# A change to a kernel

A Trainium2 kernel in raw Bass. Each change is traced through the code before it is run; then its result is given, and at the end why.

## The inputs

From the reference program:

~~~python
kernel_name = 'mk_decoder_preln_d1_seqx_r4_8a57bb'
~~~

The reference program's inputs, by name, type and shape:

~~~text
x: float32 [8, 100, 512]
ctx_2048: float32 [8, 361, 512]
L0_attn_w_qkv: float32 [1536, 512]
L0_attn_b_qkv: float32 [1536]
L0_attn_w_out: float32 [512, 512]
L0_attn_b_out: float32 [512]
L0_xattn_Wq: float32 [512, 512]
L0_xattn_bq: float32 [512]
L0_xattn_Wk: float32 [512, 512]
L0_xattn_bk: float32 [512]
L0_xattn_Wv: float32 [512, 512]
L0_xattn_bv: float32 [512]
L0_xattn_Wo: float32 [512, 512]
L0_xattn_bo: float32 [512]
L0_ffn_gate_w: float32 [8, 512]
L0_ffn_gate_b: float32 [8]
L0_ffn_W1: float32 [8, 256, 512]
L0_ffn_W2: float32 [8, 512, 256]
L0_ffn_W3: float32 [8, 256, 512]
L0_ffn_Ws1: float32 [256, 512]
L0_ffn_Ws2: float32 [512, 256]
L0_ffn_Ws3: float32 [256, 512]
~~~

## The kernel

This version passes the check below. Parts that the changes do not touch are left out, as marked.

~~~python
import concourse.bass as bass
from concourse import mybir
from contextlib import ExitStack
def decoder_layer(nc, x_d, ctx_d, wqk_d, wv_d, wout_d, bqk_d, bv_d, bout_d,
                  xwq_d, xwk_d, xwv_d, xwo_d, xbq_d, xbk_d, xbv_d, xbo_d,
                  gw_d, gb_d, iota_d, tri_d, w13_d, w2_d, out_d):
    F32 = mybir.dt.float32
    F32R = mybir.dt.float32r
    U32 = mybir.dt.uint32
    I32 = mybir.dt.int32
    ALU = mybir.AluOpType
    ACT = mybir.ActivationFunctionType
    AX = mybir.AxisListType
    B, T, D = 8, 100, 512
    S = 361
    SP = S + 1
    KD = D // 128
    NG = 4
    HD = 32
    NE = 8
    FI = 256
    NR = 128
    NT = (2 * B * T - NE) // NR + NE
    SCALE = float(HD) ** -0.5
    MASKED = -1.0e30
    EPS = 1e-5
    KEYS = [128, 128, S - 256]
    NSELF = B * NG
    PASSES = ((0, 0), (1, 0), (0, 1))
    ctx = ExitStack()
    with ctx:
        cursor = [(nc.sbuf_base + 31) // 32 * 32]
        def at(name, shape, dt, offset):
            return nc.alloc_sbuf_tensor_at(name, shape, dt, offset=offset)
# ... lines 35 to 39 left out
        def sb(name, shape, dt=F32):
            t = at(name, shape, dt, cursor[0])
            cursor[0] += size(shape)
            return t
        def sem(name):
            return ctx.enter_context(nc.semaphore(name))
        x = sb("x_res", [T, B, D])
        x_end = cursor[0]
        v = [sb(f"v_{h}", [128, 2, 3, D], F32R) for h in ("hi", "lo")]
        probs_at = cursor[0]
        P = sb("probs", [T, 4, SP])
        pt_at = cursor[0]
# ... lines 52 to 68 stand in the diff
        xbk = sb("xbk", [128, 4])
        xbv = sb("xbv", [128, 4])
        st = sb("bnst", [T, B, 6])
        mv = sb("meanvar", [T, B, 2])
        ve = sb("vareps", [T, B])
        sd = sb("sdev", [T, B])
        r0 = sb("rstd0", [T, B])
        t1 = sb("newt1", [T, B])
        t2 = sb("newt2", [T, B])
        t3 = sb("newt3", [T, B])
        rstd = sb("rstd", [T, B])
# ... lines 80 to 84 left out
        wqk = [sb(f"wqk_{h}", [128, 8, KD, 128], F32R) for h in ("hi", "lo")]
        wv = [sb(f"wv_{h}", [128, KD, D], F32R) for h in ("hi", "lo")]
        wout = [sb(f"wout_{h}", [128, KD, D], F32R) for h in ("hi", "lo")]
# ... lines 88 to 94 left out
        a_wqk = common_end
# ... lines 96 to 106 left out
        def region(start, end):
            where = [start]
            def put(name, shape, dt=F32):
                t = at(name, shape, dt, where[0])
                where[0] += size(shape)
                assert where[0] <= end, (name, where[0], end)
                return t
# ... lines 114 to 153 stand in the diff
        over = tiny("over", [T, NE, NE])
        slot_u = tiny("slot_u", [T, 2, B], U32)
        tmap = tiny("tmap", [1, NT, NE])
        tmapf = tiny("tmapf", [1, NT])
        tmapc = tiny("tmapc", [1, NT])
# ... lines 159 to 161 left out
        scores4 = ctx.enter_context(nc.psum_tensor("scores4", [128, 4, 512], F32))
        more = [ctx.enter_context(nc.psum_tensor(f"bank{i}", [128, 512], F32)) for i in range(4, 8)]
        bank = [scores4[:, i, :] for i in range(4)] + [m[:, :] for m in more]
# ... lines 165 to 170 left out
        gate_in = sem("gate_in")
# ... lines 172 to 178 left out
        var_ok = sem("var_ok")
        ln_ok = sem("ln_ok")
        sdev_ok = sem("sdev_ok")
        xn_ok = sem("xn_ok")
# ... lines 183 to 186 left out
        unit_out = sem("unit_out")
        scores_ok = sem("scores_ok")
        negmax_ok = sem("negmax_ok")
        exp_ok = sem("exp_ok")
# ... lines 191 to 197 left out
        packed = [sem(f"packed{i}") for i in range(2)]
        kpacked = [sem(f"kpacked{i}") for i in range(2)]
        q_stored = [sem(f"q_stored{i}") for i in range(2)]
# ... lines 201 to 209 stand in the diff
        sel_ok = sem("sel_ok")
        cum_mm = sem("cum_mm")
        slots_ok = sem("slots_ok")
        tmap_ok = sem("tmap_ok")
        scattered = sem("scattered")
        sraw_in = sem("sraw_in")
        s_hi = sem("s_hi")
        s_lo = sem("s_lo")
# ... lines 218 to 222 left out
        sdn_mm = sem("sdn_mm")
        sdn_out = sem("sdn_out")
# ... lines 225 to 247 left out
        units, unit_at = [], {}
        def add(*us):
            for u in us:
                unit_at[u] = len(units)
                units.append(u)
            return list(us)
# ... lines 254 to 271 left out
        boundary = add(("O", B - 1, 0))
# ... lines 273 to 276 left out
        for n in range(NSELF + 1):
            b, g = divmod(n, 4)
            a, bb = [], []
            if b + 1 < B:
                a = [("K", b + 1, g)]
                if g < 3:
# ... lines 283 to 295 stand in the diff
            prev_user.append(seen.get(k))
            seen[k] = i
            ubank.append(k)
        hi_units = [u for u in units if u[0] not in ("O", "XO")]
        hi_at = {u: i for i, u in enumerate(hi_units)}
        x_units = [u for u in units if u[0] in ("X", "X2", "X3")]
# ... lines 302 to 305 left out
        def piece(key, src, cols, hi, lo, waits):
            piece_at[key] = len(pieces)
            pieces.append((src, cols, hi, lo, waits))
# ... lines 309 to 341 left out
        def unit_io(u):
            kind, a, b = u
# ... lines 344 to 354 left out
            if kind == "K":
                return bk[:, 0:SP], [y[:, b // 2, b % 2, :] for y in knat], xbk[:, b:b + 1]
            if kind == "V":
                return bk[0:T, :], [y[0:T, a % 2, b, :] for y in v], None
# ... lines 359 to 365 stand in the diff
            return scores4[0:T, :, 0:S]
        def whole(i):
            raw = araw[:, i, :]
# ... lines 369 to 376 left out
        def _(sp):
# ... lines 378 to 388 left out
            for p in range(QP):
                if p >= 2:
                    sp.wait_ge(scores_ok, 8 * (p - 1))
                for dst, half, m0_ in ((pq[p % 2], (0, 1, 0), 0), (pk[p % 2], (0, 0, 1), 4)):
                    sp.wait_ge(unit_out, unit_at[("QK", p, m0_ + 3)] + 1)
# ... lines 394 to 397 left out
            for p in range(QP):
                sp.wait_ge(unit_out, unit_at[("Q", p, 3)] + 1)
# ... lines 400 to 403 left out
            def load_q(b):
                for r, h in enumerate((0, 1, 0)):
                    sp.dma_start(qp[32 * r:32 * r + 32, b % 2, :, :, :].rearrange("p j m t -> p j (m t)").bitcast(F32),
                                 qs_d[h][:, b, :, :].rearrange("(j d) m t -> d j (m t)", d=32)).then_inc(q_loaded[b % 2], 16)
            for par in range(2):
# ... lines 409 to 414 stand in the diff
                    if b > 0:
                        sp.wait_ge(scores_ok, NSELF + 4 * (b - 1) + 2 * h + 2)
                    for r, half in enumerate((0, 0, 1)):
                        for j in range(4):
                            sp.dma_start(kp[32 * r:32 * r + 32, j, 2 * h:2 * h + 2, :].bitcast(F32),
                                         knat[half][32 * j:32 * j + 32, h, :, :].bitcast(F32)).then_inc(kpacked[h], 16)
                if b + 1 < B:
                    load_q(b + 1) if b == 0 else None
                    if b > 0:
# ... lines 424 to 437 stand in the diff
                sp.dma_start(raw13[i][:, :, :, :].rearrange("p k i f -> p (k i f)"), w13_f[bass.ds(e * 128, 128), :]).then_inc(raw13_in[i], 16)
            def load_down(e, i):
                sp.dma_start(raw2[i][:, :, :].rearrange("p k n -> p (k n)"), w2_f[bass.ds(e * 128, 128), :]).then_inc(raw2_in[i], 16)
# ... lines 441 to 447 stand in the diff
                load_down(e, i)
            sp.wait_ge(scattered, 16 * 2 * B)
# ... lines 450 to 466 left out
        def _(pool):
            k = [0]
            def own(ins):
                k[0] += 1
                ins.then_inc(pool_step, 1)
                pool.wait_ge(pool_step, k[0])
            own(nc.gpsimd.memset(ident[:, :], 0.0))
            own(nc.gpsimd.affine_select(out=ident[:, :], in_=ident[:, :], compare_op=ALU.not_equal, fill=1.0,
                                        base=0, pattern=[[-1, 128]], channel_multiplier=1))
            own(nc.gpsimd.memset(maskf[:, :, :], 0.0))
            nc.gpsimd.affine_select(out=maskf[:, :, :], in_=maskf[:, :, :], compare_op=ALU.is_ge, fill=MASKED,
                                    base=0, pattern=[[0, 4], [-1, T]], channel_multiplier=1).then_inc(ident_ok, 1)
# ... lines 479 to 482 left out
            def load(i):
                src, cols, hi, lo, waits = pieces[i]
                pool.dma_start(stage[:, i % 2, 0:cols], src).then_inc(stage_in[i % 2], 16)
            load(0)
            for i, (src, cols, hi, lo, waits) in enumerate(pieces):
# ... lines 488 to 502 left out
                if len(hi.shape) == 4:
                    raw = raw.rearrange("p (a b c) -> p a b c", a=hi.shape[1], b=hi.shape[2])
                else:
                    raw = raw.rearrange("p (a b) -> p a b", a=hi.shape[1])
                own(nc.gpsimd.tensor_copy(hi, raw))
# ... lines 508 to 515 stand in the diff
                for c in range(2):
                    nc.gpsimd.indirect_dma_start(
                        out=xs_d, out_offset=bass.IndirectOffsetOnAxis(ap=slot_u[:, c, b:b + 1], axis=0),
                        in_=xn3[:, b, :], in_offset=None).then_inc(scattered, 16)
            def w2_low(j, i):
                pool.wait_ge(w2_hi, j + 1)
                nc.gpsimd.tensor_tensor(w2[i][1][:, :, :], raw2[i][:, :, :], w2[i][0][:, :, :], ALU.subtract).then_inc(w2_lo, 1)
# ... lines 523 to 530 left out
            for i in range(2):
                pool.wait_ge(y_stored[i], 16 * (NT // 2))
            pool.wait_ge(sdn_mm, B)
            for b in range(B):
                for c in range(2):
# ... lines 536 to 538 left out
                    nc.gpsimd.indirect_dma_start(
                        out=gath[i][:, :], out_offset=None, in_=ys_d,
# ... lines 541 to 546 stand in the diff
            act.dma_start(xbo[:, :], xbo_d.broadcast_to([T, D])).then_inc(const_in, 16)
            def std():
                act.wait_ge(var_ok, std.n + 1)
                std.n += 1
                nc.scalar.activation(sd[:, :], ve[:, :], ACT.Ln).then_inc(ln_ok, 1)
                act.wait_ge(ln_ok, std.n)
                nc.scalar.activation(r0[:, :], sd[:, :], ACT.Exp, scale=-0.5).then_inc(sdev_ok, 1)
            std.n = 0
            def unit_high(u):
                kind, a, b = u
                if kind in ("O", "XO"):
                    return
                i = unit_at[u]
                act.wait_ge(unit_mm, i + 1)
                src, dst, bias = unit_io(u)
                if kind == "QK" and a >= 1:
                    act.wait_ge(packed[(a - 1) % 2], 16 * 24 * ((a - 1) // 2 + 1))
                if kind == "V" and a >= 2:
                    act.wait_ge(pv_ok, 8 * (a - 1))
                if kind == "Q" and a >= 2:
                    act.wait_ge(q_stored[a % 2], 64 * (a // 2))
                if kind == "K" and a >= 1:
                    act.wait_ge(kpacked[b // 2], 16 * 12 * a)
                if kind == "XV":
                    act.wait_ge(pv_ok, NSELF + 4 * (a - 1))
                if bias is None:
                    nc.scalar.activation(dst[0], src, ACT.Copy).then_inc(unit_hi, 1)
                else:
                    nc.scalar.activation(dst[0], src, ACT.Identity, bias=bias).then_inc(unit_hi, 1)
# ... lines 576 to 585 left out
            def exps(n):
# ... lines 587 to 589 left out
                for j in range(4):
                    src = score_ap(n)[:, j, :]
                    last = nc.scalar.activation(P[:, j, 0:src.shape[-1]], src, ACT.Exp, bias=nb[:, j:j + 1],
                                                scale=SCALE, accum_out=rs[:, n % 2, j:j + 1])
                last.then_inc(exp_ok, 1)
            def heads_out(n):
# ... lines 596 to 599 left out
                    act.wait_ge(o_split, n // NG)
                for j in range(4):
# ... lines 602 to 607 stand in the diff
                raw, halves = whole(i)
                nc.scalar.activation(halves[0], raw, ACT.Copy).then_inc(split_hi, 1)
# ... lines 610 to 612 left out
            for first, slots in ((0, self_slots), (NSELF, cross_slots)):
                for s, (ua, ub) in enumerate(slots):
# ... lines 615 to 617 left out
                    for u in ua:
                        unit_high(u)
                    if s > 0 and nchunks(n - 1) > 2:
                        tail_high(n - 1, [2])
                    if s < NSELF:
# ... lines 623 to 640 stand in the diff
                half, it = divmod(c, 2)
                act.wait_ge(sup_mm, c + 1)
                if c >= 2:
                    act.wait_ge(sh_ok, c - 1)
                nc.scalar.activation(sg[:, c % 2, :], bank[2 * (c % 2)][:, 0:4 * T], ACT.Silu).then_inc(ssilu, 1)
                act.wait_ge(sh_ok, c + 1)
                nc.scalar.activation(hS[0][:, it, 4 * T * half:4 * T * (half + 1)], hf[:, c % 2, :], ACT.Copy).then_inc(sh_hi, 1)
            def w13_high(i, turn):
                act.wait_ge(raw13_in[i], 16 * turn)
                nc.scalar.activation(w13[i][0][:, :, :], raw13[i][:, :, :, :].rearrange("p k i f -> p k (i f)"),
                                     ACT.Copy).then_inc(w13_hi, 1)
            def rows_high(j):
                act.wait_ge(xt_mm, j + 1)
                nc.scalar.activation(xgT[0][:, :, :], bank[2][:, :].rearrange("p (k t) -> p k t", k=KD), ACT.Copy).then_inc(xt_hi, 1)
# ... lines 655 to 664 left out
            def step(i, first=False, second=False, last=False):
                for par in range(2):
# ... lines 667 to 678 left out
                    nc.scalar.activation(hTt[0][:, :, :], bank[3][:, 0:FI].rearrange("p (k t) -> p k t", k=2),
                                         ACT.Copy).then_inc(ht_hi, 1)
# ... lines 681 to 689 left out
        def _(dve):
            k = [0]
            def own(ins):
# ... lines 693 to 717 stand in the diff
            def unit_low(u):
                kind, a, b = u
                i = unit_at[u]
                if kind in ("O", "XO"):
                    dve.wait_ge(unit_mm, i + 1)
                    dve.wait_ge(bias_added, a + 1 + (B if kind == "XO" else 0))
                    nc.vector.tensor_tensor(x[:, a, :], bank[ubank[i]][0:T, :], x[:, a, :], ALU.add).then_inc(unit_out, 1)
                    return
                src, dst, bias = unit_io(u)
                dve.wait_ge(unit_hi, hi_at[u] + 1)
                if bias is None:
                    nc.vector.tensor_tensor(dst[1], src, dst[0], ALU.subtract).then_inc(unit_out, 1)
                else:
# ... lines 731 to 737 stand in the diff
                own(nc.vector.tensor_reduce(mx[:, :], score_ap(n), AX.X, ALU.max))
                if n > 0:
                    dve.wait_ge(exp_ok, n)
                nc.vector.tensor_scalar(nb[:, :], mx[:, :], -SCALE, None, ALU.mult).then_inc(negmax_ok, 1)
            def tail_low(n, chunks):
                for c in chunks:
# ... lines 744 to 746 left out
                    nc.vector.tensor_tensor(PT[1][0:kc, c, :], bank[4 + ci % 2][0:kc, 0:4 * T], PT[0][0:kc, c, :],
                                            ALU.subtract).then_inc(pt_lo, 1)
            def norm_probs(n):
                dve.wait_ge(exp_ok, n + 1)
# ... lines 751 to 755 left out
            def heads_split(n):
                b = n // NG
                dve.wait_ge(o_out, n + 1)
                if b > 0:
                    prev = ("O", b - 1, 0) if b <= B else ("XO", b - 1 - B, 0)
# ... lines 761 to 768 stand in the diff
            nc.vector.tensor_copy(identr[:, :], ident[0:T, 0:T])
            nc.vector.tensor_copy(maskr[:, :, :], maskf[:, :, :]).then_inc(consts_ok, 1)
            nc.vector.memset(zeros[:, :], 0.0).then_inc(zero_made, 1)
            for i in range(8):
                dve.wait_ge(split_hi, i + 1)
                raw, halves = whole(i)
                nc.vector.tensor_tensor(halves[1], raw, halves[0], ALU.subtract).then_inc(split_lo, 1)
# ... lines 776 to 778 left out
            for first, slots in ((0, self_slots), (NSELF, cross_slots)):
                for s, (ua, ub) in enumerate(slots):
# ... lines 781 to 785 left out
                    for u in ua:
                        unit_low(u)
                    if s > 0 and nchunks(n - 1) > 2:
                        tail_low(n - 1, [2])
                    if s < NSELF:
# ... lines 791 to 822 stand in the diff
            iob = iota[:, 0:NE].unsqueeze(1).to_broadcast([T, B, NE])
            dve.wait_ge(router_mm, 1)
            lgp = bank[4][0:T, 0:B * NE].rearrange("p (b e) -> p b e", e=NE)
            own(v_.tensor_reduce(sm["gmx"][:, :], lgp, AX.X, ALU.max))
            v_.tensor_tensor(rt["lg"][:, :, :], lgp, wide(sm["gmx"][:, :]), ALU.subtract).then_inc(logits_ok, 1)
# ... lines 828 to 830 left out
            own(v_.tensor_tensor(rt["prob"][:, :, :], rt["sc"][:, :, :], wide(sm["grc"][:, :]), ALU.mult))
            own(v_.tensor_tensor(rt["bi"][:, :, :], rt["prob"][:, :, :],
                                 gbias[:, :].unsqueeze(1).to_broadcast([T, B, NE]), ALU.add))
            for src, top, lt, cand, ix, m in (("bi", "top0", "lt", "cand", "ix0", "m0"),
# ... lines 835 to 838 left out
                own(v_.tensor_reduce(sm[top][:, :], rt[src][:, :, :], AX.X, ALU.max))
                own(v_.tensor_tensor(rt[lt][:, :, :], rt[src][:, :, :], wide(sm[top][:, :]), ALU.is_lt))
                own(v_.scalar_tensor_tensor(rt[cand][:, :, :], rt[lt][:, :, :], float(NE), iob, ALU.mult, ALU.add))
                own(v_.tensor_reduce(sm[ix][:, :], rt[cand][:, :, :], AX.X, ALU.min))
# ... lines 843 to 877 stand in the diff
                dve.wait_ge(ssilu, c + 1)
                if c >= 2:
                    dve.wait_ge(sh_hi, c - 1)
                nc.vector.tensor_tensor(hf[:, c % 2, :], bank[2 * (c % 2) + 1][:, 0:4 * T], sg[:, c % 2, :],
                                        ALU.mult).then_inc(sh_ok, 1)
                dve.wait_ge(sh_hi, c + 1)
                span = slice(4 * T * half, 4 * T * (half + 1))
                nc.vector.tensor_tensor(hS[1][:, it, span], hf[:, c % 2, :], hS[0][:, it, span], ALU.subtract).then_inc(sh_lo, 1)
            for b in range(B):
                dve.wait_ge(sdn_mm, b + 1)
                nc.vector.tensor_tensor(x[:, b, :], bank[4 + b % 3][0:T, :], x[:, b, :], ALU.add).then_inc(sdn_out, 1)
            def w13_low(j, i):
                dve.wait_ge(w13_hi, j + 1)
                nc.vector.tensor_tensor(w13[i][1][:, :, :], raw13[i][:, :, :, :].rearrange("p k i f -> p k (i f)"),
                                        w13[i][0][:, :, :], ALU.subtract).then_inc(w13_lo, 1)
            def w2_high(i, turn):
                dve.wait_ge(raw2_in[i], 16 * turn)
                nc.vector.tensor_copy(w2[i][0][:, :, :], raw2[i][:, :, :]).then_inc(w2_hi, 1)
            def rows_low(j):
                dve.wait_ge(xt_hi, j + 1)
                nc.vector.tensor_tensor(xgT[1][:, :, :], bank[2][:, :].rearrange("p (k t) -> p k t", k=KD), xgT[0][:, :, :],
                                        ALU.subtract).then_inc(xt_lo, 1)
# ... lines 900 to 923 left out
            for b in range(B):
                i = (2 * b) % 8
                dve.wait_ge(gathered[i], 16 * (b // 4 + 1))
                own(nc.vector.scalar_tensor_tensor(x[:, b, :], gath[i][:, :], sm["wt0"][:, b:b + 1], x[:, b, :], ALU.mult, ALU.add))
                dve.wait_ge(gathered[i + 1], 16 * (b // 4 + 1))
                nc.vector.scalar_tensor_tensor(x[:, b, :], gath[i + 1][:, :], sm["wt1"][:, b:b + 1], x[:, b, :],
                                               ALU.mult, ALU.add).then_inc(added, 1)
        @block.tensor
        def _(pe):
            def product(out, lhs, rhs, first=True, last=True):
                for t in range(product.tiles):
                    for i, (s, m) in enumerate(PASSES):
                        ins = nc.tensor.matmul(out, lhs(s, t), rhs(m, t), start=first and t == 0 and i == 0,
                                               stop=last and t == product.tiles - 1 and i == 2)
                return ins
            product.tiles = KD
            def unit(u):
                kind, a, b = u
                i = unit_at[u]
                bk = bank[ubank[i]]
                if prev_user[i] is not None:
# ... lines 945 to 952 stand in the diff
                        last = nc.tensor.transpose(bk[:, T * t:T * (t + 1)],
                                                   xn_tile(xn_at[u])[:, 128 * t:128 * (t + 1)],
                                                   ident[0:T, 0:T])
                elif kind == "QK":
                    pe.wait_ge(unit_out, unit_at[("X", a, 1)] + 1)
                    pe.wait_ge(split_lo, b // 2 + 1)
                    last = product(bk[:, 0:2 * T], lambda h, t: wqk[h][:, b, t, :], lambda h, t: xnT[h][:, t, :])
                elif kind == "V":
                    pe.wait_ge(unit_out, unit_at[("X", a, 1)] + 1)
                    pe.wait_ge(split_lo, 6)
                    last = product(bk[0:T, :], lambda h, t: xnT[h][:, t, T * b:T * (b + 1)], lambda h, t: wv[h][:, t, :])
                elif kind in ("O", "XO"):
                    w = wout if kind == "O" else xwo
                    pe.wait_ge(o_split, a + 1 + (B if kind == "XO" else 0))
                    if kind == "O":
                        pe.wait_ge(split_lo, 8)
                    else:
                        pe.wait_ge(late_split, piece_at[("wo", 1)] + 1)
                    last = product(bk[0:T, :], lambda h, t: oTs[h][:, t, :], lambda h, t: w[h][:, t, :])
                elif kind == "Q":
                    pe.wait_ge(unit_out, unit_at[("X2", a, 1)] + 1)
                    pe.wait_ge(late_split, piece_at[("wq", b // 2)] + 1)
                    last = product(bk[:, 0:2 * T], lambda h, t: xwq[h][:, b, t, :], lambda h, t: xnT[h][:, t, :])
                elif kind == "K":
                    pe.wait_ge(late_split, max(piece_at[("cx", a, 1)], piece_at[("wk", 1)]) + 1)
                    last = product(bk[:, 0:SP], lambda h, t: xwk[h][:, b, t, :], lambda h, t: cx[h][:, a % 2, t, :])
                elif kind == "XV":
                    pe.wait_ge(late_split, max(piece_at[("cx", a, 1)], piece_at[("wv", 1)]) + 1)
                    last = product(bk[0:KEYS[b], :], lambda h, t: cx[h][:, a % 2, t, 128 * b:128 * b + KEYS[b]],
                                   lambda h, t: xwv[h][:, t, :])
                last.then_inc(unit_mm, 1)
# ... lines 984 to 1019 left out
            def values(n):
# ... lines 1021 to 1023 left out
                buf, c0 = vslot(n)
# ... lines 1025 to 1040 left out
            for first, slots in ((0, self_slots), (NSELF, cross_slots)):
                for s, (ua, ub) in enumerate(slots):
# ... lines 1043 to 1055 left out
                    for u in ub:
                        unit(u)
                if first == 0:
                    for u in boundary:
# ... lines 1060 to 1091 stand in the diff
            for b in range(B):
                if b >= 3:
                    pe.wait_ge(sdn_out, b - 2)
                product(bank[4 + b % 3][0:T, :], lambda h, t: hS[h][:, t, T * b:T * (b + 1)],
                        lambda h, t: sw2[h][:, t, :]).then_inc(sdn_mm, 1)
# ... lines 1097 to 1178 left out
~~~

## The check

Each version is built for the chip and then run in the instruction-level simulator with its race detector on. The run must end, and the outputs must be finite and agree with the reference within bounds. A version can fail by a data race, a semaphore race, a deadlock, NaN or inf, wrong values, a read of memory that it has not written, or a refusal by the build. The simulator fills memory that was never written with NaN and refuses most reads of bytes that still belong to an earlier tile.

## Change 1, to the kernel above

~~~diff
--- before.py
+++ after.py
@@ -52,17 +52,19 @@
         PT = [sb(f"probsT_{h}", [128, 3, 4 * T], F32R) for h in ("hi", "lo")]
         oT = sb("oT", [128, NG, T])
         oTs = [sb(f"oT_{h}", [128, NG, T], F32R) for h in ("hi", "lo")]
+        stage = sb("stage", [128, 2, 1024])
+        nat_at = cursor[0]
         nat = [sb(f"nat_{h}", [128, 8, 2 * T], F32R) for h in ("hi", "lo")]
         xnT = [sb(f"xnT_{h}", [128, KD, 2 * T], F32R) for h in ("hi", "lo")]
         xn = sb("xn", [T, 2, D])
-        stage = sb("stage", [128, 2, 1024])
-        xn_end = cursor[0]
         bout = sb("bout_bc", [T, D])
+        identr = sb("identr", [T, T], F32R)
+        mask_at = cursor[0]
+        maskr = sb("maskr", [T, 4, T], F32R)
+        mask_end = cursor[0]
         xbo = sb("xbo_bc", [T, D])
         ident = sb("ident", [128, 128])
-        identr = sb("identr", [T, T], F32R)
         maskf = at("maskf", [T, 4, T], F32, probs_at)
-        maskr = sb("maskr", [T, 4, T], F32R)
         bqk = sb("bqk", [128, 8])
         bv = sb("bv", [128, 4])
         xbq = sb("xbq", [128, 4])
@@ -114,40 +116,45 @@
             return put
         early = region(a_wqk, a_wout)
         late = region(a_wout, nc.sbuf_usable_end)
-        low = region(x_end, xn_end)
+        low = region(x_end, nat_at)
+        over_mask = region(mask_at, mask_end)
+        fx_put = region(nat_at, mask_at)
+        fx = [fx_put(f"fx_{h}", [128, KD, B * T], F32R) for h in ("hi", "lo")]
         sw13 = [early(f"sw13_{h}", [128, KD, 2, FI], F32R) for h in ("hi", "lo")]
         sw2 = [early(f"sw2_{h}", [128, 2, D], F32R) for h in ("hi", "lo")]
-        raw13 = [early(f"raw13_{i}", [128, KD, 2, FI]) for i in range(2)]
+        raw13 = [None, early("raw13_1", [128, KD, 2, FI])]
+        raw13[0] = early("raw13_0", [128, KD, 2, FI])
         raw2 = [early(f"raw2_{i}", [128, 2, D]) for i in range(2)]
-        fx = [late(f"fx_{h}", [128, KD, B * T], F32R) for h in ("hi", "lo")]
+        xn_late = at("xn_late", [T, 2, D], F32, a_wqk + 16384 + 2 * 5792)
         hS = [late(f"hS_{h}", [128, 2, B * T], F32R) for h in ("hi", "lo")]
         w13 = [[None, None], [None, None]]
         w2 = [[None, None], [None, None]]
         w13[1] = [late(f"w13_1{h}", [128, KD, 2 * FI], F32R) for h in ("hi", "lo")]
         w2[1] = [late(f"w2_1{h}", [128, 2, D], F32R) for h in ("hi", "lo")]
+        xgT = [late(f"xgT_{h}", [128, KD, 128], F32R) for h in ("hi", "lo")]
+        hTt = [late(f"hTt_{h}", [128, 2, 128], F32R) for h in ("hi", "lo")]
+        sg = late("silu", [128, 2, 4 * T])
+        hf = late("hf", [128, 2, 4 * T])
+        xg = late("xg", [128, 2, D])
+        h_tile = late("h_tile", [128, 2, FI])
+        y_tile = late("y_tile", [128, 2, D])
+        s_tile = late("s_tile", [128, 2, FI])
+        lgT = late("logitsT", [NE, 7 * T])
         xn3 = low("xn3", [T, B, D])
         w13[0] = [low(f"w13_0{h}", [128, KD, 2 * FI], F32R) for h in ("hi", "lo")]
         w2[0] = [low(f"w2_0{h}", [128, 2, D], F32R) for h in ("hi", "lo")]
-        sg = low("silu", [128, 2, 4 * T])
-        hf = low("hf", [128, 2, 4 * T])
-        xg = low("xg", [128, 2, D])
-        h_tile = low("h_tile", [128, 2, FI])
-        y_tile = low("y_tile", [128, 2, D])
-        s_tile = low("s_tile", [128, 2, FI])
-        xgT = [late(f"xgT_{h}", [128, KD, 128], F32R) for h in ("hi", "lo")]
-        hTt = [late(f"hTt_{h}", [128, 2, 128], F32R) for h in ("hi", "lo")]
+        gw = over_mask("gw_raw", [128, KD, NE])
+        gwr = [over_mask(f"gw_{h}", [128, KD, NE], F32R) for h in ("hi", "lo")]
+        gbias = over_mask("gate_bias", [T, NE])
+        iota = over_mask("iota", [T, NT])
+        tri = over_mask("before", [T, NE, NE])
         tiny = low
-        gw = tiny("gw_raw", [128, KD, NE])
-        gwr = [tiny(f"gw_{h}", [128, KD, NE], F32R) for h in ("hi", "lo")]
-        gbias = tiny("gate_bias", [T, NE])
-        iota = tiny("iota", [T, NT])
-        tri = tiny("before", [T, NE, NE])
         rt = {n: tiny(n, [T, B, NE]) for n in ("lg", "sc", "prob", "bi", "lt", "cand", "m0", "bi2", "lt2", "cand2",
-                                               "m1", "pre", "rank", "slots", "ms0", "ms1", "mw0", "mw1", "below")}
+                                               "m1", "slots", "ms0", "ms1", "mw0", "mw1", "below")}
         selr = tiny("selected", [T, B, NE], F32R)
-        beforer = tiny("before_r", [T, T], F32R)
+        beforer = tiny("before_r", [T, 128], F32R)
         onesr = tiny("ones_r", [T, 128], F32R)
-        trif = tiny("before_f", [T, T])
+        trif = tiny("before_f", [T, 128])
         onesf = tiny("ones_f", [T, 128])
         sm = {n: tiny(n, [T, B]) for n in ("gmx", "gsm", "grc", "top0", "ix0", "top1", "ix1", "count", "ntile",
                                            "tstart", "tend", "s0f", "s1f", "wt0", "wt1")}
@@ -201,9 +208,13 @@
         q_loaded = [sem(f"q_loaded{i}") for i in range(2)]
         late_split = sem("late_split")
         zero_made = sem("zero_made")
+        xn3_ok = sem("xn3_ok")
         tri_made = sem("tri_made")
         zero_in = sem("zero_in")
         route_c = sem("route_c")
+        gate_mm = sem("gate_mm")
+        gate_out = sem("gate_out")
+        tri_ok = sem("tri_ok")
         router_mm = sem("router_mm")
         logits_ok = sem("logits_ok")
         gexp = sem("gexp")
@@ -283,13 +294,15 @@
                     bb = [("XV", b + 1, g)]
             if g == 3 and b > 0:
                 bb = bb + [("XO", b - 1, 0)]
+            if g == 0 and b > 1:
+                bb = bb + [("X3", b - 2, 0)]
             cross_slots.append((add(*a), add(*bb)))
         last_o = add(("XO", B - 1, 0))
-        ffn_x = add(*[("X3", b, 0) for b in range(B)])
+        last_x = add(("X3", B - 1, 0))
         first_cross = unit_at[("K", 1, 0)]
         ubank, prev_user, seen = [], [], {}
         for i, u in enumerate(units):
-            if i < first_cross or u[0] == "X3":
+            if i < first_cross:
                 k = J3[i % 3]
             else:
                 k = 7
@@ -359,7 +372,13 @@
             if kind == "XV":
                 return bk[0:KEYS[b], :], [y[0:KEYS[b], a % 2, b, :] for y in v], None
         def xn_tile(i):
-            return xn[:, i % 2, :] if i < 2 * B else xn3[:, i - 2 * B, :]
+            return (xn if i < 2 * B else xn_late)[:, i % 2, :]
+        def x3_row(s):
+            return (s - 8) // 4 if s % 4 == 0 and s >= 8 else None
+        def shared_piece(i, h):
+            if i < KD:
+                return sw13[h][:, i, :, :], raw13[0][:, i, :, :]
+            return sw2[h][:, :, :], raw2[0][:, :, :]
         def score_ap(n):
             if n < NSELF:
                 return bank[n % 2][0:T, 0:4 * T].rearrange("p (j t) -> p j t", j=4)
@@ -409,6 +428,10 @@
                 sp.wait_ge(q_stored[par], 16 * 4 * QP // 2)
             sp.wait_ge(scores_ok, NSELF)
             load_q(0)
+            sp.dma_start(gw[:, :, :], gw_d.rearrange("p (k e) -> p k e", k=KD)).then_inc(gate_in, 16)
+            sp.dma_start(gbias[:, :], gb_d.broadcast_to([T, NE])).then_inc(gate_in, 16)
+            sp.dma_start(iota[:, :], iota_d.broadcast_to([T, NT])).then_inc(gate_in, 16)
+            sp.dma_start(tri[:, :, :].rearrange("p a b -> p (a b)"), tri_d.broadcast_to([T, NE * NE])).then_inc(gate_in, 16)
             for b in range(B):
                 for h in range(2):
                     sp.wait_ge(unit_out, unit_at[("K", b, 2 * h + 1)] + 1)
@@ -424,14 +447,8 @@
                         sp.wait_ge(scores_ok, NSELF + 4 * b)
                         load_q(b + 1)
             sp.wait_ge(unit_mm, max(unit_at[("K", B - 1, 3)], unit_at[("XV", B - 1, 2)]) + 1)
-            sp.wait_ge(kpacked[1], 16 * 12 * B)
             sp.dma_start(raw13[0][:, :, :, :], w13_d[NE].rearrange("p (k i f) -> p k i f", k=KD, i=2)).then_inc(sraw_in, 16)
             sp.dma_start(raw2[0][:, :, :], w2_d[NE].rearrange("p (k n) -> p k n", k=2)).then_inc(sraw_in, 16)
-            sp.wait_ge(unit_out, unit_at[("XO", B - 1, 0)] + 1)
-            sp.dma_start(gw[:, :, :], gw_d.rearrange("p (k e) -> p k e", k=KD)).then_inc(gate_in, 16)
-            sp.dma_start(gbias[:, :], gb_d.broadcast_to([T, NE])).then_inc(gate_in, 16)
-            sp.dma_start(iota[:, :], iota_d.broadcast_to([T, NT])).then_inc(gate_in, 16)
-            sp.dma_start(tri[:, :, :].rearrange("p a b -> p (a b)"), tri_d.broadcast_to([T, NE * NE])).then_inc(gate_in, 16)
             def expert(j):
                 return sp.value_load(tmapi[0:1, bass.ds(j, 1)], min_val=0, max_val=NE - 1)
             def load_up(e, i):
@@ -441,7 +458,7 @@
             def load_x(j, i):
                 sp.dma_start(xg[:, i, :], xs_d[bass.ds(NR * j, NR), :]).then_inc(xg_in[i], 16)
             sp.wait_ge(tmap_ok, 1)
-            sp.wait_ge(s_lo, 2)
+            sp.wait_ge(s_lo, KD + 1)
             for i in range(2):
                 e = expert(i)
                 load_up(e, i)
@@ -508,8 +525,14 @@
                 nc.gpsimd.tensor_tensor(lo, raw, hi, ALU.subtract).then_inc(late_split, 1)
             pool.wait_ge(unit_out, unit_at[("XO", B - 1, 0)] + 1)
             own(nc.gpsimd.memset(onesf[:, :], 1.0))
-            nc.gpsimd.affine_select(out=trif[:, :], in_=onesf[:, 0:T], compare_op=ALU.is_gt, fill=0.0,
-                                    base=0, pattern=[[1, T]], channel_multiplier=-1).then_inc(tri_made, 1)
+            nc.gpsimd.affine_select(out=trif[:, :], in_=onesf[:, :], compare_op=ALU.is_gt, fill=0.0,
+                                    base=0, pattern=[[1, 128]], channel_multiplier=-1).then_inc(tri_made, 1)
+            for b in range(B):
+                pool.wait_ge(xn_ok, 2 * B + b + 1)
+                last = nc.gpsimd.tensor_scalar(xn3[:, b, :], x[:, b, :], mv[:, b, 0:1], rstd[:, b:b + 1],
+                                               ALU.subtract, ALU.mult)
+            last.then_inc(xn3_ok, 1)
+            pool.wait_ge(xn3_ok, 1)
             pool.wait_ge(zero_in, 16)
             pool.wait_ge(slots_ok, 1)
             for b in range(B):
@@ -541,6 +564,7 @@
                         in_offset=bass.IndirectOffsetOnAxis(ap=slot_u[:, c, b:b + 1], axis=0)).then_inc(gathered[i], 16)
         @block.scalar
         def _(act):
+            nc.scalar.preload_act_table_set("natural_log_exp_and_others")
             for dst, src in ((bqk, bqk_d), (bv, bv_d), (xbq, xbq_d), (xbk, xbk_d), (xbv, xbv_d)):
                 act.dma_start(dst[:, :], src).then_inc(const_in, 16)
             act.dma_start(bout[:, :], bout_d.broadcast_to([T, D])).then_inc(const_in, 16)
@@ -602,6 +626,13 @@
                     last = nc.scalar.activation(oT[32 * j:32 * j + 32, g, :], bank[6][32 * j:32 * j + 32, T * j:T * (j + 1)],
                                                 ACT.Identity, bias=bias[32 * j:32 * j + 32, g:g + 1])
                 last.then_inc(o_out, 1)
+            def shared_high(k):
+                act.wait_ge(sraw_in, 32)
+                for i in range(2 * k, min(2 * k + 2, KD + 1)):
+                    dst, src = shared_piece(i, 0)
+                    if i == KD:
+                        act.wait_ge(kpacked[1], 16 * 12 * B)
+                    nc.scalar.activation(dst, src, ACT.Copy).then_inc(s_hi, 1)
             std()
             for i in range(8):
                 act.wait_ge(araw_in[i], 16)
@@ -623,18 +654,21 @@
                         exps(n)
                     if s > 0:
                         heads_out(n - 1)
+                    if first > 0 and x3_row(s) is not None:
+                        std()
+                    if first > 0 and s >= NSELF - 3:
+                        shared_high(s - (NSELF - 3))
                     for u in ub:
                         unit_high(u)
                 if first == 0:
                     std()
                     for u in boundary:
                         unit_high(u)
-            act.wait_ge(sraw_in, 32)
-            nc.scalar.activation(sw13[0][:, :, :, :], raw13[0][:, :, :, :], ACT.Copy).then_inc(s_hi, 1)
-            nc.scalar.activation(sw2[0][:, :, :], raw2[0][:, :, :], ACT.Copy).then_inc(s_hi, 1)
             std()
-            for u in ffn_x:
-                unit_high(u)
+            act.wait_ge(gate_mm, 1)
+            nc.scalar.activation(lgT[:, 0:4 * T], bank[5][0:NE, 0:4 * T], ACT.Copy)
+            nc.scalar.activation(lgT[:, 4 * T:7 * T], bank[3][0:NE, 0:3 * T], ACT.Copy).then_inc(gate_out, 1)
+            unit_high(last_x[0])
             act.wait_ge(logits_ok, 1)
             nc.scalar.activation(rt["sc"][:, :, :], rt["lg"][:, :, :], ACT.Exp).then_inc(gexp, 1)
             for c in range(4):
@@ -693,25 +727,27 @@
                 k[0] += 1
                 ins.then_inc(dve_step, 1)
                 dve.wait_ge(dve_step, k[0])
-            def stats():
-                for b in range(B):
+            def stats(b0, b1):
+                for b in range(b0, b1):
                     last = nc.vector.bn_stats(st[:, b, :], x[:, b, :])
                 own(last)
-                for b in range(B):
+                for b in range(b0, b1):
                     last = nc.vector.bn_aggr(mv[:, b, :], st[:, b, :])
                 own(last)
-                nc.vector.tensor_scalar(ve[:, :], mv[:, :, 1], EPS, None, ALU.add).then_inc(var_ok, 1)
+                nc.vector.tensor_scalar(ve[:, b0:b1], mv[:, b0:b1, 1], EPS, None, ALU.add).then_inc(var_ok, 1)
                 stats.n += 1
+            def newton(b0, b1):
+                c = slice(b0, b1)
                 dve.wait_ge(sdev_ok, stats.n)
-                own(nc.vector.tensor_tensor(t1[:, :], ve[:, :], r0[:, :], ALU.mult))
-                own(nc.vector.tensor_tensor(t2[:, :], t1[:, :], r0[:, :], ALU.mult))
-                own(nc.vector.tensor_scalar(t3[:, :], t2[:, :], -0.5, 1.5, ALU.mult, ALU.add))
-                own(nc.vector.tensor_tensor(rstd[:, :], t3[:, :], r0[:, :], ALU.mult))
+                own(nc.vector.tensor_tensor(t1[:, c], ve[:, c], r0[:, c], ALU.mult))
+                own(nc.vector.tensor_tensor(t2[:, c], t1[:, c], r0[:, c], ALU.mult))
+                own(nc.vector.tensor_scalar(t3[:, c], t2[:, c], -0.5, 1.5, ALU.mult, ALU.add))
+                own(nc.vector.tensor_tensor(rstd[:, c], t3[:, c], r0[:, c], ALU.mult))
             stats.n = 0
             def normalise(i):
                 u = x_units[i]
                 b = unit_row(u)
-                if i >= 2 and u[0] != "X3":
+                if i >= 2:
                     dve.wait_ge(unit_mm, unit_at[x_units[i - 2]] + 1)
                 nc.vector.tensor_scalar(xn_tile(i), x[:, b, :], mv[:, b, 0:1], rstd[:, b:b + 1],
                                         ALU.subtract, ALU.mult).then_inc(xn_ok, 1)
@@ -731,7 +767,7 @@
                     nc.vector.scalar_tensor_tensor(dst[1], src, bias, dst[0], ALU.add, ALU.subtract).then_inc(unit_out, 1)
                 if u in xn_at:
                     nxt = xn_at[u] + 2
-                    if nxt < len(x_units) and x_units[nxt][0] == kind:
+                    if nxt < len(x_units) and x_units[nxt][0] == kind and kind != "X3":
                         normalise(nxt)
             def rowmax(n):
                 dve.wait_ge(scores_ok, n + 1)
@@ -761,8 +797,14 @@
                     dve.wait_ge(unit_mm, unit_at[prev] + 1)
                 own(nc.vector.tensor_copy(oTs[0][:, :, :], oT[:, :, :]))
                 nc.vector.tensor_tensor(oTs[1][:, :, :], oT[:, :, :], oTs[0][:, :, :], ALU.subtract).then_inc(o_split, 1)
+            def shared_low(k):
+                for i in range(2 * k, min(2 * k + 2, KD + 1)):
+                    dve.wait_ge(s_hi, i + 1)
+                    dst, src = shared_piece(i, 1)
+                    nc.vector.tensor_tensor(dst, src, shared_piece(i, 0)[0], ALU.subtract).then_inc(s_lo, 1)
             dve.wait_ge(x_in, 16)
-            stats()
+            stats(0, B)
+            newton(0, B)
             normalise(0)
             normalise(1)
             dve.wait_ge(ident_ok, 1)
@@ -791,32 +833,37 @@
                         norm_probs(n)
                     if s > 0 and (n - 1) % NG == 3:
                         heads_split(n - 1)
+                    if first > 0 and x3_row(s) is not None:
+                        newton(x3_row(s), x3_row(s) + 1)
+                        normalise(2 * B + x3_row(s))
+                    if first > 0 and s >= NSELF - 3:
+                        shared_low(s - (NSELF - 3))
                     for u in ub:
                         unit_low(u)
+                        if u[0] == "XO":
+                            dve.wait_ge(unit_out, unit_at[u] + 1)
+                            stats(u[1], u[1] + 1)
                 if first == 0:
                     unit_low(boundary[0])
-                    own(nc.vector.tensor_copy(t1[:, :], mv[:, :, 0]))
-                    stats()
+                    dve.wait_ge(unit_out, unit_at[boundary[0]] + 1)
+                    stats(0, B)
+                    newton(0, B)
                     normalise(B)
                     normalise(B + 1)
                     for u in boundary[1:]:
                         unit_low(u)
-            dve.wait_ge(s_hi, 2)
-            nc.vector.tensor_tensor(sw13[1][:, :, :, :], raw13[0][:, :, :, :], sw13[0][:, :, :, :], ALU.subtract).then_inc(s_lo, 1)
-            nc.vector.tensor_tensor(sw2[1][:, :, :], raw2[0][:, :, :], sw2[0][:, :, :], ALU.subtract).then_inc(s_lo, 1)
+                    dve.wait_ge(gate_in, 64)
+                    own(nc.vector.tensor_copy(gwr[0][:, :, :], gw[:, :, :]))
+                    nc.vector.tensor_tensor(gwr[1][:, :, :], gw[:, :, :], gwr[0][:, :, :], ALU.subtract).then_inc(route_c, 1)
             unit_low(last_o[0])
-            own(nc.vector.tensor_copy(t1[:, :], mv[:, :, 0]))
-            stats()
-            normalise(2 * B)
-            normalise(2 * B + 1)
-            dve.wait_ge(gate_in, 64)
+            dve.wait_ge(unit_out, unit_at[last_o[0]] + 1)
+            stats(B - 1, B)
             dve.wait_ge(tri_made, 1)
             nc.vector.tensor_copy(beforer[:, :], trif[:, :])
-            nc.vector.tensor_copy(onesr[:, :], onesf[:, :])
-            own(nc.vector.tensor_copy(gwr[0][:, :, :], gw[:, :, :]))
-            nc.vector.tensor_tensor(gwr[1][:, :, :], gw[:, :, :], gwr[0][:, :, :], ALU.subtract).then_inc(route_c, 1)
-            for u in ffn_x:
-                unit_low(u)
+            nc.vector.tensor_copy(onesr[:, :], onesf[:, :]).then_inc(tri_ok, 1)
+            newton(B - 1, B)
+            normalise(3 * B - 1)
+            unit_low(last_x[0])
             def wide(ap):
                 return ap.unsqueeze(2).to_broadcast([T, B, NE])
             v_ = nc.vector
@@ -843,35 +890,30 @@
                 own(v_.tensor_tensor(rt[m][:, :, :], iob, wide(sm[ix][:, :]), ALU.is_equal))
             v_.tensor_tensor(selr[:, :, :], rt["m0"][:, :, :], rt["m1"][:, :, :], ALU.add).then_inc(sel_ok, 1)
             dve.wait_ge(cum_mm, 1)
-            tot = bank[6][0:T, B * NE:2 * B * NE].rearrange("p (b e) -> p b e", e=NE)
-            cum = bank[6][0:T, 0:B * NE].rearrange("p (b e) -> p b e", e=NE)
-            own(v_.memset(rt["pre"][:, 0, :], 0.0))
-            for b in range(1, B):
-                own(v_.tensor_tensor(rt["pre"][:, b, :], tot[:, b - 1, :], rt["pre"][:, b - 1, :], ALU.add))
-            own(v_.tensor_tensor(sm["count"][:, :], tot[:, B - 1, :], rt["pre"][:, B - 1, :], ALU.add))
-            own(v_.scalar_tensor_tensor(over[:, :, :], iob, float(NR), wide(sm["count"][:, :]), ALU.mult, ALU.is_lt))
+            rank = bank[6][0:T, 0:B * NE].rearrange("p (b e) -> p b e", e=NE)
+            count = bank[6][0:T, B * NE:(B + 1) * NE]
+            own(v_.scalar_tensor_tensor(over[:, :, :], iob, float(NR), wide(count), ALU.mult, ALU.is_lt))
             own(v_.tensor_reduce(sm["ntile"][:, :], over[:, :, :], AX.X, ALU.add))
             own(v_.tensor_tensor(rt["below"][:, :, :], tri[:, :, :], sm["ntile"][:, :].unsqueeze(1).to_broadcast([T, NE, NE]),
                                  ALU.mult))
             own(v_.tensor_reduce(sm["tstart"][:, :], rt["below"][:, :, :], AX.X, ALU.add))
+            own(v_.scalar_tensor_tensor(rt["slots"][:, :, :], sm["tstart"][:, :].unsqueeze(1).to_broadcast([T, B, NE]),
+                                        float(NR), rank, ALU.mult, ALU.add))
+            v_.tensor_tensor(rt["ms0"][:, :, :], rt["m0"][:, :, :], rt["slots"][:, :, :], ALU.mult)
+            own(v_.tensor_tensor(rt["ms1"][:, :, :], rt["m1"][:, :, :], rt["slots"][:, :, :], ALU.mult))
+            v_.tensor_reduce(sm["s0f"][:, :], rt["ms0"][:, :, :], AX.X, ALU.add)
+            own(v_.tensor_reduce(sm["s1f"][:, :], rt["ms1"][:, :, :], AX.X, ALU.add))
+            v_.tensor_copy(slot_u[:, 0, :], sm["s0f"][:, :])
+            v_.tensor_copy(slot_u[:, 1, :], sm["s1f"][:, :]).then_inc(slots_ok, 1)
             own(v_.tensor_tensor(sm["tend"][:, :], sm["tstart"][:, :], sm["ntile"][:, :], ALU.add))
             own(v_.tensor_tensor(tmap[:, :, :], sm["tend"][0:1, :].unsqueeze(1).to_broadcast([1, NT, NE]),
                                  iota[0:1, :].unsqueeze(2).to_broadcast([1, NT, NE]), ALU.is_le))
             own(v_.tensor_reduce(tmapf[:, :], tmap[:, :, :], AX.X, ALU.add))
             own(v_.tensor_scalar(tmapc[:, :], tmapf[:, :], float(NE - 1), None, ALU.min))
             v_.tensor_copy(tmapi[:, :], tmapc[:, :]).then_inc(tmap_ok, 1)
-            own(v_.tensor_tensor(rt["rank"][:, :, :], cum, rt["pre"][:, :, :], ALU.add))
-            own(v_.scalar_tensor_tensor(rt["slots"][:, :, :], sm["tstart"][:, :].unsqueeze(1).to_broadcast([T, B, NE]),
-                                        float(NR), rt["rank"][:, :, :], ALU.mult, ALU.add))
-            own(v_.tensor_tensor(rt["ms0"][:, :, :], rt["m0"][:, :, :], rt["slots"][:, :, :], ALU.mult))
-            own(v_.tensor_tensor(rt["ms1"][:, :, :], rt["m1"][:, :, :], rt["slots"][:, :, :], ALU.mult))
-            own(v_.tensor_reduce(sm["s0f"][:, :], rt["ms0"][:, :, :], AX.X, ALU.add))
-            own(v_.tensor_reduce(sm["s1f"][:, :], rt["ms1"][:, :, :], AX.X, ALU.add))
-            v_.tensor_copy(slot_u[:, 0, :], sm["s0f"][:, :])
-            v_.tensor_copy(slot_u[:, 1, :], sm["s1f"][:, :]).then_inc(slots_ok, 1)
-            own(v_.tensor_tensor(rt["mw0"][:, :, :], rt["m0"][:, :, :], rt["prob"][:, :, :], ALU.mult))
+            v_.tensor_tensor(rt["mw0"][:, :, :], rt["m0"][:, :, :], rt["prob"][:, :, :], ALU.mult)
             own(v_.tensor_tensor(rt["mw1"][:, :, :], rt["m1"][:, :, :], rt["prob"][:, :, :], ALU.mult))
-            own(v_.tensor_reduce(sm["wt0"][:, :], rt["mw0"][:, :, :], AX.X, ALU.add))
+            v_.tensor_reduce(sm["wt0"][:, :], rt["mw0"][:, :, :], AX.X, ALU.add)
             own(v_.tensor_reduce(sm["wt1"][:, :], rt["mw1"][:, :, :], AX.X, ALU.add))
             for c in range(4):
                 half, it = divmod(c, 2)
@@ -945,8 +987,6 @@
                     pe.wait_ge(unit_out, prev_user[i] + 1)
                 if kind in ("X", "X2", "X3"):
                     pe.wait_ge(xn_ok, xn_at[u] + 1)
-                    if kind == "X3" and a == 0:
-                        pe.wait_ge(exp_ok, 2 * NSELF)
                     if xn_at[u] == 0:
                         pe.wait_ge(ident_ok, 1)
                     for t in range(KD):
@@ -1060,32 +1100,43 @@
                         unit(u)
             for u in last_o:
                 unit(u)
-            def logits(b):
-                if b == 0:
-                    pe.wait_ge(route_c, 1)
-                pe.wait_ge(unit_out, unit_at[("X3", b, 0)] + 1)
-                return product(bank[4][0:T, NE * b:NE * (b + 1)], lambda h, t: fx[h][:, t, T * b:T * (b + 1)],
-                               lambda h, t: gwr[h][:, t, :])
-            for i, u in enumerate(ffn_x):
-                unit(u)
-                if i > 0:
-                    logits(i - 1)
-            logits(B - 1).then_inc(router_mm, 1)
-            for c in range(4):
+            pe.wait_ge(route_c, 1)
+            pe.wait_ge(unit_out, unit_at[("X3", B - 2, 0)] + 1)
+            pe.wait_ge(exp_ok, 2 * NSELF)
+            for out, c0, c1 in ((bank[5], 0, 4), (bank[3], 4, 7)):
+                last = product(out[0:NE, 0:T * (c1 - c0)], lambda h, t: gwr[h][:, t, :],
+                               lambda h, t: fx[h][:, t, T * c0:T * c1])
+            last.then_inc(gate_mm, 1)
+            def shared_up(c):
                 half, it = divmod(c, 2)
-                if c == 0:
-                    pe.wait_ge(s_lo, 2)
                 if c >= 2:
                     pe.wait_ge(sh_ok, c - 1)
                 for w in range(2):
                     last = product(bank[2 * (c % 2) + w][:, 0:4 * T], lambda h, t: sw13[h][:, t, w, 128 * it:128 * (it + 1)],
                                    lambda h, t: fx[h][:, t, 4 * T * half:4 * T * (half + 1)])
                 last.then_inc(sup_mm, 1)
-                if c == 1:
-                    pe.wait_ge(sel_ok, 1)
-                    sel = selr[:, :, :].rearrange("p b e -> p (b e)")
-                    nc.tensor.matmul(bank[6][0:T, 0:B * NE], beforer[:, :], sel, start=True, stop=True)
-                    nc.tensor.matmul(bank[6][:, B * NE:2 * B * NE], onesr[:, :], sel, start=True, stop=True).then_inc(cum_mm, 1)
+            unit(last_x[0])
+            pe.wait_ge(gate_out, 1)
+            for b in range(B - 1):
+                nc.tensor.transpose(bank[4][0:T, NE * b:NE * (b + 1)], lgT[:, T * b:T * (b + 1)], ident[0:NE, 0:NE])
+            pe.wait_ge(unit_out, unit_at[last_x[0]] + 1)
+            product(bank[4][0:T, NE * (B - 1):NE * B], lambda h, t: fx[h][:, t, T * (B - 1):T * B],
+                    lambda h, t: gwr[h][:, t, :]).then_inc(router_mm, 1)
+            pe.wait_ge(s_lo, KD + 1)
+            shared_up(0)
+            pe.wait_ge(sel_ok, 1)
+            pe.wait_ge(tri_ok, 1)
+            nc.tensor.matmul(bank[6][:, 0:B * NE], beforer[:, :], selr[:, :, :].rearrange("p b e -> p (b e)"),
+                             start=True, stop=False)
+            for d in range(1, B):
+                nc.tensor.matmul(bank[6][:, NE * d:NE * B], onesr[:, :], selr[:, 0:B - d, :].rearrange("p b e -> p (b e)"),
+                                 start=False, stop=d == B - 1)
+            for b in range(B):
+                last = nc.tensor.matmul(bank[6][:, NE * B:NE * (B + 1)], onesr[:, :], selr[:, b, :],
+                                        start=b == 0, stop=b == B - 1)
+            last.then_inc(cum_mm, 1)
+            for c in range(1, 4):
+                shared_up(c)
             pe.wait_ge(sh_lo, 4)
             pe.wait_ge(slots_ok, 1)
             product.tiles = 2
~~~

### Trace

1. Hunks in order.
 - Buffers: `stage` moves before `nat_at`; `identr` and `maskr` move; `fx` overlays `nat`, `xnT`, `xn`, `bout` and `identr`; router constants overlay `maskr`; `xn_late` is fixed at `a_wqk+27968`; `raw13` order swaps; many tiles move from `low` to `late`; `lgT` is new.
 - Semaphores added: `xn3_ok`, `gate_mm`, `gate_out`, `tri_ok`.
 - X3 units enter cross slots; only row 7 stays at the end (`last_x`).
 - SP: gate loads move earlier and one kpacked wait moves to ACT. Pool: now computes `xn3`. ACT: table preload, `shared_high`, per-slot `std`, `lgT` copies.
 - DVE: ranged `stats` and `newton`, `shared_low`, shorter routing chain. PE: batched gate product on banks 5 and 3, transposes to bank 4, prefix matmuls in bank 6.

2. Does `fx` fit? Needed: 2·4·800·4 = 25600 bytes. Available: nat 12800, xnT 6400, xn 4096, bout 2048, identr 400, that is 25744 before padding. It fits. The first X3 write is in cross slot 8, after Q and X2. SP waits `q_stored` before `load_q(0)`, so the cross scores follow the stores from `nat`. `maskr` holds 1600 bytes; its new tenants need about 770. SP loads them behind `sp.wait_ge(scores_ok, NSELF)`, after every self score.

3. Early region: sw13 16384, sw2 8192, raw13 16384, raw2 8192 make 49152, exactly wqk 32768 plus wv 16384. `raw13_1` covers 24576..32768 and `xn_late` 27968..32064, inside it; that expert load follows `tmap_ok`, long after the last transpose. The offset 16384 + 2·5792 matches two `knat` halves, which overlay `sw2`; ACT waits `kpacked[1]` at 16·12·B before piece KD. Other cross-phase tenants are declared in lines left out, so nothing is concluded about them.

4. Low space: v 24576, probs 5792, PT 9600, oT 1600, oTs 3200, stage 8192 make 52960. xn3 16384, w13_0 16384 and w2_0 8192 leave 12000 for tiny tiles: 17·256 = 4352 for `rt`, roughly 8.3 KB altogether in the visible names. Room remains.

5. Slots: XO(b-1) goes in slot 4b+3 and X3(b-2) in slot 4b. So XO(0) is slot 7 and X3(0) slot 8; XO(6) is slot 31 and X3(6) slot 32. `x3_row(8)` = 0 and `x3_row(32)` = 6, matching. `var_ok` increments: 1 + 1 + 7 + 1 = 10; `std()` calls on ACT: the same 10. ACT writes all of `r0`, but the next `std` needs a `var_ok` that DVE issues after the previous `newton`. `newton` in turn waits `sdev_ok`, so `ve` is not rewritten while `Ln` reads it.

6. `normalise(2B+row)` waits `unit_mm` of `x_units[i-2]`, which protects the two-deep `xn_late`. The final `normalise(3B-1)` brings `xn_ok` to 24, matching Pool's last wait `2 * B + b + 1` at b = 7.

7. Could DVE deadlock on `gate_in` 64 at the boundary? SP reaches these loads after the Q stores and `scores_ok` 32; boundary units were all lowered before that wait. It proceeds. `shared_high(0)` is at slot 29: `sraw_in` needs K(7,3) and XV(7,2), in slots up to 27, and SP needs `scores_ok` 60, also already given. Pieces are 0-1, 2-3, 4 and an empty k = 3, totalling KD+1 = 5.

8. Gate: out [8, 400] in bank 5 and [8, 300] in bank 3, within 512 columns. `exp_ok` 64 clears bank 3's readers, and X3(6)'s `unit_out` follows the DVE tail reads of bank 5. `gate_out` orders `lgT` before seven [8,100] to [100,8] transposes. The last product's start clears bits, not data, over its bank, as the Trainium skill's PSUM page says; the finished transposes survive.

9. Bank 6: the d loop adds earlier rows to block b, so block b gets all b' < b, plus the within-row prefix. Counts start another group at column 64 only after the rank group has finished. `tri_ok` and `sel_ok` guard operands. The DVE operations reading `rank` or `count` have one PSUM tensor input each.

10. Shortened DVE chain: `ms0` is unmarked but followed by `own(ms1)`; `s0f` by `own(s1f)`; `mw0` by `own(mw1)`. With the strict FIFO, those later completions cover the earlier ones.

11. Pool's new reads: `nc.gpsimd.tensor_scalar(xn3[:, b, :], x[:, b, :], mv[:, b, 0:1], rstd[:, b:b + 1]`. Inputs are ordered by `xn_ok`. The output area is free once XO(7) is out. Legal in SBUF. The next question is who rewrites `x`. DVE does: `dve.wait_ge(sdn_mm, b + 1)` then `nc.vector.tensor_tensor(x[:, b, :], bank[4 + b % 3][0:T, :], x[:, b, :], ALU.add)`.

12. Is that write held behind Pool's read? `xn3_ok` is waited on only by Pool. Following `sdn_mm` backwards for b = 0: PE waits `sh_lo` 4 and `slots_ok` 1, both from DVE; before them `s_lo`, `sel_ok`, `tri_ok`, `gate_out`. The sole recent Pool contribution is `tri_made`, incremented by the `affine_select` issued before the xn3 loop. ACT's `ssilu` and `sh_hi` bring only PE and DVE. `scattered` reaches SP, whose later loads are not upstream of these first sdn products.

13. Previously DVE wrote `xn3` itself, ahead of the sdn adds, and the `own` waits on DVE between the two gave the order. Now Pool could hold at row 0 while DVE runs routing and adds the shared expert to `x[:, 0, :]`. For b = 7 the position is the same: `sdn_mm` 8 and `sdn_out` 5 involve PE and DVE only. Engines run independently and synchronise only through semaphores, as the Trainium skill's architecture overview states. Typical timing favours Pool, but no wait makes it certain.

14. Remaining: `mv` and `rstd` have no later printed write. Pool waits `xn3_ok` before scattering, so `xn3` itself is ordered. The Trainium skill does not say how the table preload is treated.

15. Weighing: layout, counts and arithmetic hold on the printed lines. The unordered pair of Pool reading `x` and DVE overwriting it remains, present in every schedule as a missing order even where timing keeps values right. The forecast is a data race; the chief doubt is whether the detector flags accesses well apart in time.

Verdict before the run: it fails with a data race (chance of passing: 23 in 100).

### Result

The version failed with a data race.

~~~text
RaceCondition: Single-core race (core 0)
WRITE(x_res_49) without proper synchronization with prior op READ(x_res_49) which is Pool instruction #100, but this WRITE is only synchronized with Pool instructions through #99.
Prior Instruction I-973 :  PL TensorScalarPtr wait:S[xn_ok]>=17 out=[dt.float32@xn3_141_set:[[4096, 100], [1, 512]]] in=[dt.float32@x_res_49_set:[[4096, 100], [1, 512]], dt.float32@meanvar_76_set:[[16, 100], [1, 1]], dt.float32@rstd_83_set:[[8, 100], [1, 1]]] op0=AluOpType.subtract reverse0=False op1=AluOpType.mult reverse1=False apply_transpose=False is_tensor_scalar_addr=False is_scalar_tensor_tensor=False is_tensor_tensor_scan=False negate_second_output=False 
Current Instruction I-4610 : DVE TensorTensor wait:S[sdn_mm]>=1 out=[dt.float32@x_res_49_set:[[4096, 100], [1, 512]]] in=[dt.float32@bank4_set:[[512, 100], [1, 512]], dt.float32@x_res_49_set:[[4096, 100], [1, 512]]] op=AluOpType.add  update:S[sdn_out]++1
~~~

## Trying a fix

Steps 11 to 13 found this fault. The message's Pool instruction #100 is the `xn3` `tensor_scalar` with `xn_ok` >= 17, row 0; the DVE write waits `sdn_mm` >= 1 and is ordered only through Pool #99. DVE needs a wait on `xn3_ok` before its adds.

~~~diff
--- before.py
+++ after.py
@@ -926,4 +926,5 @@
                 span = slice(4 * T * half, 4 * T * (half + 1))
                 nc.vector.tensor_tensor(hS[1][:, it, span], hf[:, c % 2, :], hS[0][:, it, span], ALU.subtract).then_inc(sh_lo, 1)
+            dve.wait_ge(xn3_ok, 1)
             for b in range(B):
                 dve.wait_ge(sdn_mm, b + 1)
~~~

`xn3_ok` rises on Pool's eighth row, so one wait covers all eight reads before the first add and the later gather adds. No cycle forms: Pool needs `xn_ok` 24 and the last XO output, both issued by DVE earlier. No count or byte changes. The remaining risk is a fault in the expert or gather part, which the stopped run had not checked, with tenants moved between regions. Chance of passing: 77 in 100.

The patched version passed the check.

The run confirms that the one wait meets the check; the patched version was not run on a chip. It cures the fault: every Pool read of `x` now precedes the first shared-expert add. It gives up any overlap of those adds with Pool's remaining rows. A `pe.wait_ge(xn3_ok, 1)` before PE's first shared-expert down product would carry the same order to DVE through `sdn_mm`.

## Why change 1 failed

The deciding rule, from the Trainium skill's architecture overview: engines synchronise only through semaphores. Before the change, `normalise` read `x` ahead of the add on DVE itself, with DVE's `own` waits between the two.

On a chip a late Pool row could normalise `x` with the shared expert already added, sending wrong rows to `xs_d`; not run, and usual timing may hide it.

The trace in hindsight. The forecast was right, by the reported cause; steps 11 to 13 decide the case and hold.

Step 3's placing of `knat` over `sw2` rests on left-out lines and an offset match. Step 15's doubt, whether the detector flags accesses far apart in time, is settled only in part: the message argues from the missing order and does not say how far apart in time the two ran. The trace asserted no second fault. The patched version adds only the wait, so the check also accepted the layout and counts; the chip remains untested.

To carry over. When a computation moves to another engine, list every later write to its inputs, here `x`, and find a semaphore from the new reader that each writer waits on, directly or through other engines. The old order may have come only from waits between the two on the engine that they shared.
